# A change to a kernel

A Trainium2 kernel in Tile for eight cores. Each change is traced through the code before it is run; then its result is given, and at the end why.

## The inputs

From the reference program:

~~~python
kernel_name = 'mk_pixart_resid_d1_seqx_r2_48d257'
~~~

The reference program's inputs, by name, type and shape, before any split over the cores:

~~~text
x: bfloat16 [8, 512, 512]
ctx_1024: bfloat16 [8, 512, 512]
cond_1024: bfloat16 [8, 512]
L0_xcond_fusion_W: bfloat16 [512, 1024]
L0_xcond_fusion_b: bfloat16 [512]
L0_xcond_ln_gamma: bfloat16 [512]
L0_xcond_ln_beta: bfloat16 [512]
L0_ffn_W_fc: bfloat16 [2048, 512]
L0_ffn_ln_w: bfloat16 [2048]
L0_ffn_ln_b: bfloat16 [2048]
L0_ffn_W_proj: bfloat16 [512, 2048]
~~~

## The kernel

This version passes the check below.

~~~python
import concourse.bass as bass
import concourse.tile as tile
from concourse import mybir
from concourse.masks import make_identity
AF = mybir.ActivationFunctionType
ALU = mybir.AluOpType
BF = mybir.dt.bfloat16
F32 = mybir.dt.float32
ET = mybir.EngineType
MESH = ("core_a", "core_b", "hbm")
def input_shard_spec():
    return {
        "x": (MESH, None, None),
        "L0_xcond_fusion_W": (MESH, None),
        "L0_xcond_fusion_b": (MESH,),
        "L0_ffn_W_fc": (MESH, None),
        "L0_ffn_W_proj": (None, MESH),
        "L0_ffn_ln_w": (MESH,),
        "L0_ffn_ln_b": (MESH,),
    }
def kernel(tc, ins, outs):
    nc = tc.nc
    out = outs[0]
    x, ctx, cond = ins["x"], ins["ctx_1024"], ins["cond_1024"]
    gam, bet = ins["L0_xcond_ln_gamma"], ins["L0_xcond_ln_beta"]
    GROUPS = [list(range(8))]
    pid = nc.sync.partition_id()
    with tc.sbuf_pool(name="cst", bufs=1) as cst, \
            tc.sbuf_pool(name="sm", bufs=4) as sm, \
            tc.psum_pool(name="pu", bufs=1) as pu:
        wk_cm = tc.sbuf_pool(name="wka", bufs=2)
        wk = wk_cm.__enter__()
        def ps_bf(tag="prep", bufs=1):
            return pu.tile([128, 1024], BF, name=tag, bufs=bufs)
        def ps_f(tag="prep", bufs=1):
            return pu.tile([128, 512], F32, name=tag, bufs=bufs)
        def ps_u(d):
            return ps_f("u%d" % d, 2)
        x_sb = cst.tile([128, 4, 512], BF, name="x_sb")
        xv = x[0].rearrange("(t p) d -> p t d", p=128)
        nc.scalar.dma_start(out=x_sb[:, 0:2, :], in_=xv[:, 0:2, :])
        nc.sync.dma_start(out=x_sb[:, 2:4, :], in_=xv[:, 2:4, :])
        ctx0 = wk.tile([128, 4, 512], BF, name="big0", bufs=1)
        nc.scalar.dma_start(out=ctx0[:], in_=ctx[0].rearrange("(t p) i -> p t i", p=128))
        lA = pid // 4 + 1
        rowu = (pid % 4) * 128
        wall = cst.tile([128, 2, 512], BF, name="wall")
        gcol = cst.tile([128, 4], BF, name="gcol")
        bcol_ = cst.tile([128, 4], BF, name="bcol")
        c0row = cst.tile([128, 512], BF, name="c0row")
        gb2 = cst.tile([128, 512], BF, name="gb2")
        nc.gpsimd.memset(c0row[:], 0.0)
        nc.gpsimd.memset(gb2[:], 0.0)
        cbc = cst.tile([128, 3], BF, name="cbc")
        wfu = cst.tile([64, 2, 512], BF, name="wfu")
        fc_mine = cst.tile([128, 2, 512], BF, name="fc_mine")
        pr_mine = cst.tile([128, 4, 256], BF, name="pr_mine")
        lnw = cst.tile([128, 2], BF, name="lnw")
        lnb = cst.tile([128, 2], BF, name="lnb")
        def ld(o, i):
            nc.sync.dma_start(out=o, in_=i)
        ld(wall[:, 0, :], ctx[bass.ds(lA, 1), bass.ds(rowu, 128), :].rearrange("l p i -> p (l i)"))
        ld(gcol[:], gam.rearrange("(t p) -> p t", p=128))
        ld(c0row[0:1, :], cond[0:1, :])
        ld(fc_mine[:], ins["L0_ffn_W_fc"].rearrange("(t p) d -> p t d", p=128))
        ld(pr_mine[:], ins["L0_ffn_W_proj"].rearrange("(t p) h -> p t h", p=128))
        ld(wall[:, 1, :], ctx[3, bass.ds(rowu, 128), :])
        ld(wfu[:], ins["L0_xcond_fusion_W"].rearrange("p (l i) -> p l i", l=2))
        ld(bcol_[:], bet.rearrange("(t p) -> p t", p=128))
        ld(cbc[:, 0:1], cond[bass.ds(lA, 1), bass.ds(rowu, 128)].rearrange("l p -> p l"))
        ld(cbc[:, 1:2], cond[3:4, bass.ds(rowu, 128)].rearrange("l p -> p l"))
        ld(cbc[0:64, 2:3], ins["L0_xcond_fusion_b"].rearrange("(p o) -> p o", o=1))
        ld(gb2[0:1, :], gam.rearrange("(o h) -> o h", o=1))
        ld(gb2[1:2, :], bet.rearrange("(o h) -> o h", o=1))
        ld(lnw[:], ins["L0_ffn_ln_w"].rearrange("(t p) -> p t", p=128))
        ld(lnb[:], ins["L0_ffn_ln_b"].rearrange("(t p) -> p t", p=128))
        ident = cst.tile([128, 128], BF, name="ident")
        make_identity(nc, ident[:])
        identf = cst.tile([128, 128], F32, name="identf")
        ones = cst.tile([128, 512], BF, name="ones")
        nc.vector.memset(ones[:], 1.0)
        warm = sm.tile([128, 1], BF, name="warm", bufs=1)
        nc.scalar.activation(warm[:], ones[:, 0:1], AF.Sigmoid)
        wp = ps_f("res1")
        for _ in range(6):
            nc.tensor.matmul(wp[:], ones[:, 0:128], ones[:], start=True, stop=True)
        def keep_warm(n):
            for _ in range(n):
                nc.tensor.matmul(wp[:], ones[:, 0:128], ones[:], start=True, stop=True)
        def dummies(n):
            p = ps_f()
            for _ in range(n):
                nc.tensor.matmul(p[:], ones[:, 0:128], ones[:], start=True, stop=True)
        inv512 = cst.tile([128, 1], BF, name="inv512")
        nc.vector.memset(inv512[:], 1.0 / 512)
        inv2048 = cst.tile([128, 1], BF, name="inv2048")
        nc.vector.memset(inv2048[:], 1.0 / 2048)
        onesf = cst.tile([128, 128], F32, name="onesf")
        nc.gpsimd.memset(onesf[:], 1.0)
        mhalf = cst.tile([128, 8], F32, name="mhalf")
        nc.gpsimd.memset(mhalf[:], -0.5)
        dg = cst.tile([128, 4, 128], BF, name="dg")
        gf = cst.tile([128, 4], F32, name="gf")
        cT_m = cst.tile([128, 2, 4, 128], BF, name="cT_m")
        fu_m = cst.tile([128, 2, 4, 64], BF, name="fu_m")
        cTA = cst.tile([128, 8, 4, 128], BF, name="cTA")
        cTB = cst.tile([128, 8, 4, 128], BF, name="cTB")
        fusT = cst.tile([128, 8, 2, 4, 64], BF, name="fusT")
        brow0_m = cst.tile([2, 128], BF, name="brow0_m")
        brow0 = cst.tile([128, 8, 128], BF, name="brow0")
        brow_m = cst.tile([2, 192], BF, name="brow_m")
        brow = cst.tile([128, 8, 192], BF, name="brow")
        nc.gpsimd.memset(brow0[:], 0.0)
        nc.gpsimd.memset(brow[:], 0.0)
        nbt = {}
        for i in range(8):
            nbt[i] = cst.tile([128, 256], BF, name="nbt%d" % i)
        fcT_m = cst.tile([128, 4, 256], BF, name="fcT_m")
        fcT = cst.tile([128, 8, 4, 256], BF, name="fcT")
        prT_m = cst.tile([128, 2, 512], BF, name="prT_m")
        prT = cst.tile([128, 8, 2, 512], BF, name="prT")
        asum_m = cst.tile([128, 2], F32, name="asum_m")
        asum = cst.tile([128, 8, 2], F32, name="asum")
        cc_m = cst.tile([128, 4, 2], F32, name="cc_m")
        ccg = cst.tile([128, 8, 4, 2], F32, name="ccg")
        with tc.collective(replica_groups=GROUPS, sems=9,
                           shared_outs=[cTA[:], cTB[:], fusT[:], brow0[0:2], brow[0:2], fcT[:], prT[:], asum[:], ccg[:]]) as cc:
            S = cc.sems
            def gather(dst, src, pat, sem):
                cc.remote_dma_broadcast_einops(dst, src, remote_sem=sem, repeat=pat)
                cc.wait_inc(sem, 16, acquire=[dst])
            def rstd_of(var, n):
                ve = sm.tile([128, 4], F32, name="ve")
                nc.vector.tensor_scalar(ve[:, 0:n], var, 1e-5, None, ALU.add)
                rs = sm.tile([128, 4], F32, name="rs")
                nc.gpsimd.tensor_tensor(rs[:, 0:n], ve[:, 0:n], mhalf[:, 0:n], ALU.pow)
                return rs
            order = tc.manual_schedule(engines={ET.DVE, ET.Activation, ET.PE, ET.Pool})
            order.__enter__()
            idn = cst.tile([128, 128], BF, name="idn")
            cb = cst.tile([128, 3, 2], BF, name="cb")
            bt2 = cst.tile([128, 4, 2], BF, name="bt2")
            ng = cst.tile([128, 4], BF, name="ng")
            wT = wk.tile([128, 3, 512], BF, name="wT", bufs=1)
            W0 = cst.tile([128, 4, 512], BF, name="W0")
            c12 = cst.tile([128, 2, 512], F32, name="c12")
            xb = cst.tile([128, 4, 512], BF, name="xb")
            wb = cst.tile([128, 2, 2], BF, name="wb")
            lnwf = cst.tile([128, 2], F32, name="lnwf")
            th = cst.tile([128, 2], F32, name="th")
            nth = cst.tile([128, 2], F32, name="nth")
            st6 = sm.tile([128, 4, 6], F32, name="bst")
            mv = sm.tile([128, 4, 2], F32, name="mv")
            xn = wk.tile([128, 4, 512], BF, name="big1", bufs=1)
            xT = {c: cst.tile([128, 4, 256], BF, name="xT%d" % c) for c in range(2)}
            def bn(t):
                nc.vector.bn_stats(st6[:, t, :], x_sb[:, t, :])
                nc.vector.bn_aggr(mv[:, t, :], st6[:, t, :])
            def xnorm(t, rs):
                nc.vector.tensor_scalar(xn[:, t, :], x_sb[:, t, :], mv[:, t, 0:1], rs[:, t % 2:t % 2 + 1], ALU.subtract, ALU.mult)
            def w0_T(kp):
                p = ps_bf(("prep", "res0")[kp])
                for i in range(2):
                    for t in range(4):
                        nc.tensor.transpose(p[:, i * 512 + t * 128:i * 512 + (t + 1) * 128],
                                            ctx0[:, t, (kp * 2 + i) * 128:(kp * 2 + i + 1) * 128], ident[:])
                return p
            def xT_T(c):
                p = ps_bf("u1", 2)
                for k in range(4):
                    for t in range(2):
                        o = k * 256 + t * 128
                        nc.tensor.transpose(p[:, o:o + 128], xn[:, 2 * c + t, k * 128:(k + 1) * 128], ident[:])
                return p
            def row_T(u):
                p = ps_bf(("res0", "res0", "prep")[u])
                if u < 2:
                    for k in range(4):
                        nc.tensor.transpose(p[:, k * 128:(k + 1) * 128], wall[:, u, k * 128:(k + 1) * 128], ident[:])
                else:
                    for i in range(2):
                        for k in range(4):
                            o = (i * 4 + k) * 64
                            nc.tensor.transpose(p[:, o:o + 64], wfu[:, i, k * 128:(k + 1) * 128], ident[0:64, 0:64])
                return p
            bn(0)
            bn(1)
            rs01 = rstd_of(mv[:, 0:2, 1], 2)
            bn(2)
            xnorm(0, rs01)
            xnorm(1, rs01)
            bn(3)
            rs23 = rstd_of(mv[:, 2:4, 1], 2)
            pA, pB = w0_T(0), w0_T(1)
            nc.scalar.copy(W0[:, 0:2, :], pA[:])
            nc.vector.tensor_copy(W0[:, 2:4, :], pB[:])
            nc.gpsimd.tensor_copy(gf[:], gcol[:])
            for h in range(4):
                nc.gpsimd.tensor_scalar(dg[:, h, :], ident[:], gf[:, h:h + 1], None, ALU.mult)
            nc.gpsimd.tensor_scalar(ng[:], gcol[:], -1.0 / 512, None, ALU.mult)
            p = xT_T(0)
            nc.vector.tensor_copy(xT[0][:, 0:2, :], p[:, 0:512])
            nc.scalar.copy(xT[0][:, 2:4, :], p[:, 512:1024])
            keep_warm(2)
            xnorm(2, rs23)
            xnorm(3, rs23)
            p = row_T(0)
            nc.scalar.copy(wT[:, 0, :], p[:, 0:512])
            nc.gpsimd.memset(cb[:], 0.0)
            nc.gpsimd.memset(bt2[:], 0.0)
            nc.gpsimd.tensor_copy(cb[:, 0:2, 0], cbc[:, 0:2])
            nc.gpsimd.tensor_copy(cb[0:64, 2, 0:1], cbc[0:64, 2:3])
            nc.gpsimd.tensor_copy(bt2[:, :, 1], bcol_[:])
            def unit(u, dst):
                q = ps_f(("res1", "res0", "res1")[u])
                n, parts = (128, 1) if u < 2 else (64, 2)
                for i in range(parts):
                    o = i * 256
                    for k in range(4):
                        rhs = wT[:, u, o + k * n:o + (k + 1) * n].rearrange("p (o f) -> p o f", o=1).to_broadcast([128, 4, n])
                        nc.tensor.matmul(q[:, o:o + 4 * n], ng[:, k:k + 1].to_broadcast([128, 128]), rhs, start=(k == 0), stop=False)
                    for k in range(4):
                        sl = slice(o + k * n, o + (k + 1) * n)
                        nc.tensor.matmul(q[:, sl], dg[:, k, :], wT[:, u, sl], start=False, stop=(k == 3))
                nc.scalar.copy(dst, q[:])
            def bias_mm(o, u):
                nc.tensor.matmul(o, cb[:, u, :], ident[:], start=True, stop=False)
                for k in range(4):
                    nc.tensor.matmul(o, bt2[:, k, :], wT[:, u, k * 128:(k + 1) * 128], start=False, stop=(k == 3))
            def bias_row0():
                p = ps_f()
                bias_mm(p[0:2, 0:128], 0)
                nc.scalar.copy(brow0_m[:], p[0:2, 0:128])
            def bias_rows():
                p = ps_f()
                bias_mm(p[0:2, 0:128], 1)
                nc.tensor.matmul(p[0:2, 128:192], cb[0:64, 2, :], ident[0:64, 0:64], start=True, stop=False)
                for i in range(8):
                    nc.tensor.matmul(p[0:2, 128:192], bt2[:, i % 4, :], wT[:, 2, i * 64:(i + 1) * 64], start=False, stop=(i == 7))
                nc.scalar.copy(brow_m[:], p[0:2, 0:192])
            def abs_sum(k):
                w = (fc_mine, pr_mine)[k]
                junk = wk.tile([128, 1024], BF, name="qpos", bufs=1)
                nc.scalar.activation(junk[:], w[:], AF.Abs, accum_out=asum_m[:, k:k + 1])
            def identities():
                nc.gpsimd.tensor_copy(identf[:], ident[:])
                nc.gpsimd.tensor_scalar(idn[:], ident[:], -1.0, None, ALU.mult)
            def thresholds():
                as2 = sm.tile([128, 2], F32, name="as2")
                nc.vector.tensor_reduce(as2[:], asum[:].rearrange("p r f -> p f r"), mybir.AxisListType.X, ALU.add)
                thp = ps_f()
                nc.tensor.matmul(thp[:, 0:2], onesf[:], as2[:], start=True, stop=True)
                nc.vector.tensor_scalar(th[:], thp[:, 0:2], 0.5 / (2048 * 512), 0.5e-6, ALU.mult, ALU.add)
                nc.vector.tensor_scalar(th[:], th[:], 1.0 + 2.0 ** -22, None, ALU.mult)
                nc.vector.tensor_scalar(nth[:], th[:], -1.0, None, ALU.mult)
            sg = {}
            def tern(w, j):
                if j == 0:
                    sg[w] = wk.tile([128, 2, 512], BF, name="big%d" % w, bufs=1)
                src = (fc_mine, pr_mine)[w][:].rearrange("p a b -> p (a b)")[:, j * 512:(j + 1) * 512]
                gt = wk.tile([128, 512], BF, name="th_", bufs=3)
                nc.vector.tensor_scalar(gt[:], src, th[:, w:w + 1], None, ALU.is_gt)
                nc.vector.scalar_tensor_tensor(sg[w][:, j, :], src, nth[:, w:w + 1], gt[:], ALU.is_lt, ALU.subtract)
            def sgn_T(p, po, w, o):
                nc.tensor.matmul(p[:, po:po + 128], sg[w][:, o // 512, o % 512:o % 512 + 128], idn[:], start=True, stop=True)
            fcp = {}
            def fc_T(kp):
                p = fcp[kp] = ps_f()
                for k in range(2):
                    for t in range(2):
                        sgn_T(p, k * 256 + t * 128, 0, t * 512 + (kp * 2 + k) * 128)
            def fc_C(kp):
                nc.scalar.copy(fcT_m[:, kp * 2:kp * 2 + 2, :], fcp[kp][:])
            def ln_cols():
                nc.vector.tensor_copy(wb[:, :, 0], lnw[:])
                nc.vector.tensor_copy(wb[:, :, 1], lnb[:])
                nc.vector.tensor_copy(lnwf[:], lnw[:])
            prQd = {}
            prp = {}
            def pr_T(j):
                p = prp[j] = ps_f()
                for t in range(4):
                    sgn_T(p, t * 128, 1, t * 256 + j * 128)
            def pr_C(j):
                if j == 0:
                    prQd[0] = wk.tile([128, 2, 512], BF, name="qpos", bufs=1)
                nc.scalar.copy(prQd[0][:, j, :], prp[j][:])
                nc.scalar.mul(prT_m[:, j, :], prp[j][:], lnwf[:, j:j + 1])
            def cc_cols():
                ccp = ps_f()
                prQ = prQd[0]
                for dt in range(4):
                    for j in range(2):
                        nc.tensor.matmul(ccp[:, dt * 2:dt * 2 + 2], prQ[:, j, dt * 128:(dt + 1) * 128], wb[:, j, :], start=(j == 0), stop=(j == 1))
                nc.vector.tensor_copy(cc_m[:], ccp[:, 0:8])
            ccs = cst.tile([128, 8], F32, name="ccs")
            def c_row(q):
                if q == 0:
                    nc.vector.tensor_reduce(ccs[:], ccg[:].rearrange("p r j f -> p (j f) r"), mybir.AxisListType.X, ALU.add)
                bc = ps_f()
                for dt in range(4):
                    nc.tensor.matmul(bc[:, dt * 128:(dt + 1) * 128], ccs[:, dt * 2 + q:dt * 2 + q + 1].to_broadcast([128, 128]), identf[:], start=True, stop=True)
                nc.scalar.copy(c12[:, q, :], bc[:])
            fbt = {}
            def f_bias():
                p = ps_f()
                nc.tensor.matmul(p[:], ones[:, 0:128], brow[:, :, 128:192], start=True, stop=True)
                fbt[0] = wk.tile([128, 1, 512], BF, name="qpos", bufs=1)
                nc.scalar.copy(fbt[0][:, 0, :], p[:])
            def x_bias(q):
                sl = slice(2 * q, 2 * q + 2)
                nc.vector.tensor_tensor(xb[:, sl, :], x_sb[:, sl, :], fbt[0][:].to_broadcast([128, 2, 512]), ALU.add)
            inp = {(d, c): xT[c] for d in range(2) for c in range(2)}
            nbp = {}
            rfin, rsfin = {}, {}
            for d in range(2):
                rsfin[d] = cst.tile([128, 4], F32, name="rsf%d" % d)
            stt = pu.tile([128, 2, 256], F32, name="st", bufs=1)
            def wcol(l, k, h):
                if l == 0:
                    return W0[:, k, h * 128:(h + 1) * 128]
                if l == 3:
                    return cTB[:, h, k, :]
                return cTA[:, (l - 1) * 4 + h, k, :]
            def bcol(l, h):
                if l == 3:
                    return brow[:, h, 0:128]
                return brow0[:, (l - 1) * 4 + h, :]
            steps = {}
            class Step:
                def __init__(self, i):
                    self.i = i
                    self.l, self.ci, self.d = i // 4, (i % 4) // 2, i % 2
                    self.c = self.ci if self.d == 0 else 1 - self.ci
                    self.own_gates = i < 2 or i >= 4
                    self.gt = {} if self.own_gates else steps[3 - i].gt
                    self.u, self.sc, self.sq = {}, {}, {}
                def g_pe(self, hp, i):
                    l, d, c = self.l, self.d, self.c
                    if i == 0:
                        self.u[hp] = ps_u(d)
                    h = hp * 2 + i
                    us = self.u[hp][:, i * 256:(i + 1) * 256]
                    brw = c0row[:, h * 128:(h + 1) * 128] if l == 0 else bcol(l, h)
                    nc.tensor.matmul(us, brw, ones[:, 0:256], start=True, stop=False)
                    for k in range(4):
                        nc.tensor.matmul(us, wcol(l, k, h), inp[d, c][:, k, :], start=False, stop=(k == 3))
                def g_act(self, hp):
                    self.g_at(hp)
                    self.g_z(hp)
                def g_at(self, hp):
                    u = self.u[hp]
                    a_t = wk.tile([128, 512], F32, name="a_t", bufs=8)
                    b_t = wk.tile([128, 512], BF, name="b_t", bufs=8)
                    th_ = wk.tile([128, 512], BF, name="th_", bufs=3)
                    nc.scalar.activation(a_t[:], u[:], AF.Sigmoid, scale=-1.0)
                    nc.scalar.activation(th_[:], u[:], AF.Tanh)
                    self.gt[hp] = [a_t, b_t, th_, None]
                def g_z(self, hp):
                    if hp == 0:
                        z = wk.tile([128, 512], BF, name="z")
                        nc.scalar.activation(z[:], self.u[hp][:], AF.Sigmoid)
                        self.gt[hp][3] = z
                def d_max(self, hp):
                    a_t = self.gt[hp][0]
                    nc.vector.tensor_scalar(a_t[:], a_t[:], 1e-8, None, ALU.max)
                def d_mul(self, hp):
                    a_t, b_t, th_, z = self.gt[hp]
                    if hp == 0:
                        (nc.vector if self.i < 2 else nc.gpsimd).tensor_tensor(b_t[:], z[:], th_[:], ALU.mult)
                    else:
                        nc.vector.scalar_tensor_tensor(b_t[:], a_t[:], 1.0, th_[:], ALU.subtract, ALU.mult)
                def scan(self, hp, i):
                    l, d = self.l, self.d
                    a_t, b_t = self.gt[hp][0:2]
                    if hp == 0 and i == 0:
                        pool = cst if l == 3 else wk
                        self.r = pool.tile([128, 4, 256], BF, name="r%d%d%s" % (d, self.c, "f" if l == 3 else ""))
                    if i == 0:
                        self.sc[hp] = self.r[:, hp * 2:hp * 2 + 2, :] if l == 0 else wk.tile([128, 2, 256], BF, name="sc", bufs=6)
                    last = 255 if d == 0 else 0
                    init = 0.0 if self.ci == 0 else steps[self.i - 2].sc[hp][:, i, last:last + 1]
                    op1 = ALU.add if hp == 0 else ALU.subtract
                    dst, a, b = self.sc[hp][:, i, :], a_t[:, i * 256:(i + 1) * 256], b_t[:, i * 256:(i + 1) * 256]
                    if d == 1:
                        dst, a, b = dst[:, ::-1], a[:, ::-1], b[:, ::-1]
                    nc.vector.tensor_tensor_scan(dst, a, b, init, ALU.mult, op1)
                def r_pe(self, hp):
                    if self.l == 0:
                        return
                    d, c = self.d, self.c
                    self.rp = ps_f("res%d" % d)
                    nc.tensor.matmul(self.rp[:], ident[:], self.sc[hp][:].rearrange("p a b -> p (a b)"), start=True, stop=False)
                    for i in range(2):
                        h = hp * 2 + i
                        sl = slice(i * 256, (i + 1) * 256)
                        nc.tensor.matmul(self.rp[:, sl], dg[:, h, :], self.tin[:, h, :], start=False, stop=False)
                        nc.tensor.matmul(self.rp[:, sl], gb2[:, h * 128:(h + 1) * 128], self.nbin[:], start=False, stop=(i == 1))
                def r_act(self, hp):
                    if self.l == 3:
                        rfin[self.d, self.c] = self.r
                    if self.l > 0:
                        nc.scalar.copy(self.r[:, hp * 2:hp * 2 + 2, :], self.rp[:])
                    self.sq[hp] = wk.tile([128, 2, 256], BF, name="sq", bufs=6)
                    rr_ = self.r[:, hp * 2:hp * 2 + 2, :]
                    if self.i * 2 + hp in (1, 3, 5, 7, 28, 29, 30):
                        nc.scalar.activation(self.sq[hp][:], rr_, AF.Square)
                    else:
                        nc.gpsimd.tensor_tensor(self.sq[hp][:], rr_, rr_, ALU.mult)
                def stats(self):
                    st = stt[:, self.d, :]
                    for sb in range(2):
                        bl = slice(sb * 128, (sb + 1) * 128)
                        for k in range(4):
                            nc.tensor.matmul(st[:, sb:sb + 1], self.r[:, k, bl], inv512[:], start=(k == 0), stop=(k == 3))
                        for k in range(4):
                            nc.tensor.matmul(st[:, 2 + sb:3 + sb], self.sq[k // 2][:, k % 2, bl], inv512[:], start=(k == 0), stop=(k == 3))
                def t_ss(self):
                    self.ss = sm.tile([128, 4], F32, name="ss")
                    nc.vector.tensor_copy(self.ss[:], stt[:, self.d, 0:4])
                def t_m2(self):
                    self.m2 = sm.tile([128, 2], F32, name="m2")
                    nc.vector.tensor_tensor(self.m2[:], self.ss[:, 0:2], self.ss[:, 0:2], ALU.mult)
                def t_ve(self):
                    ve = sm.tile([128, 2], F32, name="vs")
                    nc.vector.scalar_tensor_tensor(ve[:], self.ss[:, 2:4], 1e-5, self.m2[:], ALU.add, ALU.subtract)
                    if self.l == 3:
                        nc.gpsimd.tensor_tensor(rsfin[self.d][:, 2 * self.c:2 * self.c + 2], ve[:], mhalf[:, 0:2], ALU.pow)
                        return
                    self.AB = sm.tile([128, 2, 3], BF, name="AB")
                    nc.gpsimd.memset(self.AB[:, :, 2], 1.0)
                    nc.gpsimd.tensor_tensor(self.AB[:, :, 0], ve[:], mhalf[:, 0:2], ALU.pow)
                def t_ab(self):
                    if self.l == 3:
                        return
                    nc.vector.scalar_tensor_tensor(self.AB[:, :, 1], self.ss[:, 0:2], -1.0, self.AB[:, :, 0], ALU.mult, ALU.mult)
                def t_bc(self):
                    if self.l == 3:
                        return
                    for sb in range(2):
                        nc.tensor.matmul(stt[:, self.d, sb * 128:(sb + 1) * 128], self.AB[:, sb, 0:1].to_broadcast([128, 128]), ident[:], start=True, stop=True)
                def t_bcs(self):
                    if self.l == 3:
                        return
                    self.bcs = wk.tile([128, 1, 256], BF, name="bcs", bufs=4)
                    nc.scalar.copy(self.bcs[:, 0, :], stt[:, self.d, :])
                def t_t(self):
                    if self.l == 3:
                        return
                    tt = wk.tile([128, 4, 256], BF, name="t%d%d" % (self.d, self.c))
                    nc.vector.tensor_tensor(tt[:], self.r[:], self.bcs[:].to_broadcast([128, 4, 256]), ALU.mult)
                    inp[self.d, self.c] = tt
                def t_nrow(self):
                    if self.l == 3:
                        return
                    for sb in range(2):
                        nc.tensor.matmul(stt[0:2, self.d, sb * 128:(sb + 1) * 128], self.AB[:, sb, 1:3], ident[:], start=True, stop=True)
                def t_nb(self):
                    if self.l == 3:
                        return
                    nb = nbt[(self.d * 2 + self.c) * 2 + self.l % 2]
                    nc.scalar.copy(nb[0:2, :], stt[0:2, self.d, :])
                    nbp[self.d, self.c] = nb
            def get(i):
                return steps.get(i)
            def rows12():
                p1, p2 = row_T(1), row_T(2)
                nc.scalar.copy(wT[:, 1, :], p1[:, 0:512])
                nc.scalar.copy(wT[:, 2, :], p2[:, 0:512])
            extra = {
                1: [lambda: rows12(), lambda: unit(1, cT_m[:, 1, :, :]), lambda: abs_sum(0)],
                2: [lambda: abs_sum(1), lambda: identities(), lambda: ln_cols(), lambda: bias_rows()],
                3: [lambda: unit(2, fu_m[:])],
                4: [lambda: thresholds()],
                5: [lambda: tern(1, 0)],
                6: [lambda: tern(1, 1)],
                7: [lambda: pr_T(0)],
                8: [lambda: pr_T(1), lambda: tern(0, 0)],
                9: [lambda: cc_cols(), lambda: tern(0, 1)],
                10: [lambda: fc_T(0)],
                11: [lambda: fc_T(1)],
                12: [lambda: f_bias()],
                13: [lambda: x_bias(1)],
            }
            acts = {8: lambda: pr_C(0), 9: lambda: pr_C(1), 11: lambda: fc_C(0), 12: lambda: fc_C(1)}
            mid = {
                1: lambda: dummies(6),
                2: lambda: dummies(4),
                3: lambda: (gather(asum[:], asum_m[:], "R p f -> S p R f", S[4]),
                            gather(cTB[:], cT_m[:, 1, :, :], "R p k f -> S p R k f", S[1])),
                4: lambda: gather(brow[0:2, :, :], brow_m[:], "R p f -> S p R f", S[3]),
                5: lambda: gather(fusT[:], fu_m[:], "R p l k f -> S p R l k f", S[2]),
                10: lambda: gather(prT[:], prT_m[:], "R p j f -> S p R j f", S[6]),
                11: lambda: gather(ccg[:], cc_m[:], "R p j f -> S p R j f", S[7]),
                13: lambda: gather(fcT[:], fcT_m[:], "R p k f -> S p R k f", S[5]),
            }
            S0 = steps[0] = Step(0)
            S0.g_pe(0, 0)
            S0.g_pe(0, 1)
            S0.g_act(0)
            p = xT_T(1)
            S0.d_max(0)
            nc.vector.tensor_copy(xT[1][:, 0:2, :], p[:, 0:512])
            nc.vector.tensor_copy(xT[1][:, 2:4, :], p[:, 512:1024])
            S0.g_pe(1, 0)
            S0.g_pe(1, 1)
            S0.g_act(1)
            unit(0, cT_m[:, 0, :, :])
            gather(cTA[:], cT_m[:, 0, :, :], "R p k f -> S p R k f", S[0])
            for i in range(8):
                nc.gpsimd.memset(nbt[i][:], 0.0)
            for i in range(15):
                A, B, C = steps[i], get(i - 1), get(i - 2)
                N = None
                if i + 1 < 16:
                    steps[i + 1] = Step(i + 1)
                    N = steps[i + 1] if steps[i + 1].own_gates else None
                    if steps[i + 1].l > 0:
                        steps[i + 1].tin, steps[i + 1].nbin = inp[steps[i + 1].d, steps[i + 1].c], nbp[steps[i + 1].d, steps[i + 1].c]
                M = mid.get(i)
                if B:
                    B.r_pe(1)
                if A.own_gates and i:
                    A.d_max(0)
                if C:
                    C.t_ss()
                if A.own_gates and i < 2:
                    A.d_mul(0)
                if N:
                    N.g_pe(0, 0)
                    N.g_pe(0, 1)
                if i == 0:
                    bias_row0()
                A.scan(0, 0)
                if C:
                    C.t_m2()
                A.scan(0, 1)
                if C:
                    C.t_ve()
                if B:
                    B.r_act(1)
                if A.own_gates:
                    A.d_mul(1)
                    A.d_max(1)
                if C:
                    C.t_ab()
                    C.t_bc()
                A.r_pe(0)
                if N:
                    N.g_at(0)
                if C:
                    C.t_bcs()
                if N:
                    N.g_z(0)
                    if i:
                        N.d_mul(0)
                if i in acts:
                    acts[i]()
                A.scan(1, 0)
                if C:
                    C.t_t()
                A.scan(1, 1)
                if N:
                    N.g_pe(1, 0)
                if C:
                    C.t_nrow()
                if N:
                    N.g_pe(1, 1)
                if B:
                    B.stats()
                A.r_act(0)
                if i == 0:
                    gather(brow0[0:2, :, :], brow0_m[:], "R p f -> S p R f", S[8])
                if M:
                    M()
                if C:
                    C.t_nb()
                if N:
                    N.g_act(1)
                for f in extra.get(i, ()):
                    f()
        A, B = steps[15], steps[14]
        X2 = {}
        x2T, acc, fp = {}, {}, {}
        g = {1: [cTA[:, 0:4].rearrange("p a k f -> p (a k f)").rearrange("p (h s) -> p h s", h=8),
                 cTA[:, 4:8].rearrange("p a k f -> p (a k f)").rearrange("p (h s) -> p h s", h=8)],
             0: [t[:].rearrange("p a f -> p (a f)").rearrange("p (h s) -> p h s", h=8) for t in (W0, x_sb)]}
        for s_, t in ((1, fc_mine[:].rearrange("p a f -> p (a f)")), (0, pr_mine[:].rearrange("p a f -> p (a f)"))):
            x2T[s_] = t.rearrange("p (k s) -> p k s", k=4)
        xn2v = cT_m[:].rearrange("p a k f -> p (a k f)")
        def x2(t):
            return X2[t // 2][:, t % 2, :]
        def f_pe(d, t, tag, bufs=2):
            f = ps_f(tag, bufs)
            fp[d, t] = f
            for k in range(4):
                nc.tensor.matmul(f[:], rfin[d, t // 2][:, k, (t % 2) * 128:(t % 2 + 1) * 128], fusT[:, :, d, k, :], start=(k == 0), stop=(k == 3))
        def f_st(d, t, first):
            nc.vector.scalar_tensor_tensor(x2(t), fp[d, t][:], rsfin[d][:, t:t + 1], xb[:, t, :] if first else x2(t), ALU.mult, ALU.add)
        nrm = {}
        def bnx(t):
            st6 = sm.tile([128, 6], F32, name="bst2")
            mv = sm.tile([128, 2], F32, name="mv2")
            nc.vector.bn_stats(st6[:], x2(t))
            nc.vector.bn_aggr(mv[:], st6[:])
            nrm[t] = (mv, rstd_of(mv[:, 1:2], 1))
        def xn2(t):
            mv, rs = nrm[t]
            nc.vector.tensor_scalar(xn2v[:, (t % 2) * 512:(t % 2 + 1) * 512], x2(t), mv[:, 0:1], rs[:, 0:1], ALU.subtract, ALU.mult)
            nc.gpsimd.tensor_tensor(x2(t), x2(t), c12[:, 1, :], ALU.add)
        def x2_T(t, tag):
            p = ps_bf(tag)
            for k in range(4):
                o = (t % 2) * 512 + k * 128
                nc.tensor.transpose(p[:, k * 128:(k + 1) * 128], xn2v[:, o:o + 128], ident[:])
            nc.scalar.copy(x2T[t // 2][:, :, (t % 2) * 128:(t % 2 + 1) * 128], p[:, 0:512])
        def ffn1_h(s, hg, ip):
            gg = g[s][hg // 2][:, hg % 2 * 4:hg % 2 * 4 + 4, :]
            u = pu.tile([128, 2, 256], F32, name="u%d" % ip, bufs=2)
            for i in range(2):
                h = hg * 4 + ip * 2 + i
                for k in range(4):
                    nc.tensor.matmul(u[:, i, :], fcT[:, h // 2, k, (h % 2) * 128:(h % 2 + 1) * 128], x2T[s][:, k, :], start=(k == 0), stop=(k == 3))
            nc.scalar.activation(gg[:, ip * 2:ip * 2 + 2, :], u[:], AF.Gelu)
        def ffn1(s, hg):
            gg = g[s][hg // 2][:, hg % 2 * 4:hg % 2 * 4 + 4, :]
            ffn1_h(s, hg, 0)
            ffn1_h(s, hg, 1)
            if hg == 0:
                acc[s] = (wk.tile([128, 4, 256], BF, name="t0%d" % s), wk.tile([128, 4, 256], BF, name="t1%d" % s))
                nc.scalar.activation(acc[s][1][:], gg, AF.Square)
        def ffn1_acc(s, hg):
            gg = g[s][hg // 2][:, hg % 2 * 4:hg % 2 * 4 + 4, :]
            accg, accq = acc[s]
            sq = wk.tile([128, 4, 256], BF, name="r0%d" % (hg % 2))
            nc.scalar.activation(sq[:], gg, AF.Square)
            nc.vector.tensor_tensor(accg[:], g[s][0][:, 0:4, :] if hg == 1 else accg[:], gg, ALU.add)
            nc.vector.tensor_tensor(accq[:], accq[:], sq[:], ALU.add)
        nr = {}
        def ffn_stats(s):
            accg, accq = acc[s]
            st = ps_f()
            for b in range(2):
                for q, a_ in enumerate((accg, accq)):
                    for k in range(4):
                        nc.tensor.matmul(st[:, q * 2 + b:q * 2 + b + 1], a_[:, k, b * 128:(b + 1) * 128], inv2048[:], start=(k == 0), stop=(k == 3))
            nm = sm.tile([128, 2], F32, name="nm")
            nc.vector.tensor_scalar(nm[:], st[:, 0:2], -1.0, None, ALU.mult)
            m2 = sm.tile([128, 2], F32, name="m2b")
            nc.vector.tensor_tensor(m2[:], nm[:], nm[:], ALU.mult)
            ve = sm.tile([128, 2], F32, name="veb")
            nc.vector.scalar_tensor_tensor(ve[:], st[:, 2:4], 1e-5, m2[:], ALU.add, ALU.subtract)
            rr = sm.tile([128, 2], F32, name="rrb")
            nc.gpsimd.tensor_tensor(rr[:], ve[:], mhalf[:, 0:2], ALU.pow)
            nr[s] = (nm, rr)
        for q in (1, 0):
            X2[q] = wk.tile([128, 2, 512], F32, name="big%d" % q, bufs=1)
        P = steps[13]
        B.r_pe(1)
        A.d_max(0)
        P.t_ss()
        A.scan(0, 0)
        P.t_m2()
        B.r_act(1)
        A.scan(0, 1)
        P.t_ve()
        f_pe(1, 2, "u1")
        f_pe(1, 3, "u1")
        A.r_pe(0)
        B.stats()
        A.d_mul(1)
        A.d_max(1)
        f_pe(0, 2, "u0")
        f_pe(0, 3, "u0")
        B.t_ss()
        f_st(1, 2, True)
        B.t_m2()
        f_st(1, 3, True)
        B.t_ve()
        A.r_act(0)
        nc.scalar.activation(warm[:], A.sq[0][:, 0, 0:1], AF.Gelu)
        A.scan(1, 0)
        f_st(0, 2, False)
        f_st(0, 3, False)
        bnx(2)
        bnx(3)
        f_pe(0, 0, "u1")
        f_pe(0, 1, "u1")
        c_row(0)
        c_row(1)
        xn2(2)
        xn2(3)
        A.scan(1, 1)
        x2_T(2, "res0")
        x2_T(3, "res0")
        A.r_pe(1)
        A.r_act(1)
        x_bias(0)
        f_st(0, 0, True)
        f_st(0, 1, True)
        ffn1(1, 0)
        A.stats()
        A.t_ss()
        A.t_m2()
        A.t_ve()
        ffn1(1, 1)
        f_pe(1, 0, "res0", 1)
        f_pe(1, 1, "res1", 1)
        f_st(1, 0, False)
        bnx(0)
        f_st(1, 1, False)
        bnx(1)
        xn2(0)
        xn2(1)
        ffn1_acc(1, 1)
        ffn1(1, 2)
        ffn1_acc(1, 2)
        ffn1_h(1, 3, 0)
        x2_T(0, "res0")
        x2_T(1, "res1")
        ffn1_h(1, 3, 1)
        ffn1_acc(1, 3)
        ffn1(0, 0)
        ffn_stats(1)
        ffn1(0, 1)
        ffn1_acc(0, 1)
        ffn1(0, 2)
        ffn1_acc(0, 2)
        ffn1(0, 3)
        ffn1_acc(0, 3)
        order.__exit__(None, None, None)
        fcf = fcT[:].rearrange("p r k f -> p (r k f)")
        ogv = {2: fusT[:].rearrange("p r l k f -> p r (l k f)"), 3: cTB[:].rearrange("p r k f -> p r (k f)"),
               0: fcf[:, 0:4096].rearrange("p (r f) -> p r f", r=8), 1: fcf[:, 4096:8192].rearrange("p (r f) -> p r f", r=8)}
        with tc.collective(replica_groups=GROUPS, sems=4, shared_outs=[fusT[:], cTB[:], fcT[:]]) as cc:
            S = cc.sems
            for n, t in enumerate((2, 3, 0, 1)):
                s, tb = t // 2, t % 2
                nm, rr = nr[s]
                o = ps_u(t % 2)
                for h in range(16):
                    nc.tensor.matmul(o[:], g[s][h // 8][:, h % 8, tb * 128:(tb + 1) * 128], prT[:, h // 2, h % 2, :], start=(h == 0), stop=(h == 15))
                if n == 0:
                    ffn_stats(0)
                t1 = wk.tile([128, 512], F32, name="a_t", bufs=8)
                om = xT[s][:, tb * 2:tb * 2 + 2, :].rearrange("p a f -> p (a f)")
                nc.vector.scalar_tensor_tensor(t1[:], c12[:, 0, :], nm[:, tb:tb + 1], o[:], ALU.mult, ALU.add)
                nc.vector.scalar_tensor_tensor(om, t1[:], rr[:, tb:tb + 1], x2(t), ALU.mult, ALU.add)
                cc.remote_dma_broadcast_einops(ogv[t], om, remote_sem=S[t], repeat="R p f -> S p R f")
                cc.wait_inc(S[t], 16, acquire=[ogv[t]])
                eng = nc.sync if t % 2 == 0 else nc.scalar
                eng.dma_start(out=out[:, t * 128:(t + 1) * 128, :].rearrange("b p d -> p b d"), in_=ogv[t])
        wk_cm.__exit__(None, None, None)
~~~

## The check

Each version is built for the chip and then run in the instruction-level simulator with its race detector on. The run must end, and the outputs must be finite and agree with the reference within bounds. A version can fail by a data race, a semaphore race, a deadlock, NaN or inf, wrong values, a read of memory that it has not written, or a refusal by the build. The simulator fills memory that was never written with NaN and refuses most reads of bytes that still belong to an earlier tile. Tile gives a tile its slot at its first write; tiles of one tag take their slots in the order in which the code first writes them, while other ready work may be reordered; a deadlock over slots is found when the kernel is built. The race detector takes semaphore waits and drains, with what follows from them, as order. Queue order serves between TensorE's matmuls and transposes, except in the row-tile case below; on another engine it does not order a compute instruction's write after an earlier compute instruction's read, whatever the distance. It also counts as data races, when nothing orders them, two engines on one PSUM bank and 32-partition quadrant, reads included; two matmuls from different row tiles of one tiling mode into one bank and quadrant; and two Pool instructions in which different Q7 cores both read or both write the same 16 partitions, the cores being counted from each operand's start partition. A wait on an engine's compute instruction covers its earlier compute instructions. Most reads of SBUF or PSUM bytes last written under another tensor's name are refused, padding included.

## Change 1, to the kernel above

~~~diff
--- before.py
+++ after.py
@@ -123,8 +123,10 @@
         asum = cst.tile([128, 8, 2], F32, name="asum")
         cc_m = cst.tile([128, 4, 2], F32, name="cc_m")
         ccg = cst.tile([128, 8, 4, 2], F32, name="ccg")
-        with tc.collective(replica_groups=GROUPS, sems=9,
-                           shared_outs=[cTA[:], cTB[:], fusT[:], brow0[0:2], brow[0:2], fcT[:], prT[:], asum[:], ccg[:]]) as cc:
+        cc_cm = tc.collective(replica_groups=GROUPS, sems=9,
+                              shared_outs=[cTA[:], cTB[:], fusT[:], brow0[0:2], brow[0:2], fcT[:], prT[:], asum[:], ccg[:]])
+        cc = cc_cm.__enter__()
+        if True:
             S = cc.sems
             def gather(dst, src, pat, sem):
                 cc.remote_dma_broadcast_einops(dst, src, remote_sem=sem, repeat=pat)
@@ -244,7 +246,7 @@
                 nc.scalar.activation(junk[:], w[:], AF.Abs, accum_out=asum_m[:, k:k + 1])
             def identities():
                 nc.gpsimd.tensor_copy(identf[:], ident[:])
-                nc.gpsimd.tensor_scalar(idn[:], ident[:], -1.0, None, ALU.mult)
+                nc.gpsimd.tensor_scalar(idn[:], ident[:], 0.5, None, ALU.mult)
             def thresholds():
                 as2 = sm.tile([128, 2], F32, name="as2")
                 nc.vector.tensor_reduce(as2[:], asum[:].rearrange("p r f -> p f r"), mybir.AxisListType.X, ALU.add)
@@ -254,15 +256,15 @@
                 nc.vector.tensor_scalar(th[:], th[:], 1.0 + 2.0 ** -22, None, ALU.mult)
                 nc.vector.tensor_scalar(nth[:], th[:], -1.0, None, ALU.mult)
             sg = {}
-            def tern(w, j):
-                if j == 0:
-                    sg[w] = wk.tile([128, 2, 512], BF, name="big%d" % w, bufs=1)
-                src = (fc_mine, pr_mine)[w][:].rearrange("p a b -> p (a b)")[:, j * 512:(j + 1) * 512]
-                gt = wk.tile([128, 512], BF, name="th_", bufs=3)
-                nc.vector.tensor_scalar(gt[:], src, th[:, w:w + 1], None, ALU.is_gt)
-                nc.vector.scalar_tensor_tensor(sg[w][:, j, :], src, nth[:, w:w + 1], gt[:], ALU.is_lt, ALU.subtract)
+            def signs(w, i, j):
+                if i == 0 and j == 0:
+                    sg[w] = wk.tile([128, 2, 1024], BF, name="big%d" % w, bufs=1)
+                src = (fc_mine, pr_mine)[w]
+                sl = slice(j * 512, (j + 1) * 512)
+                nc.scalar.activation(sg[w][:, i, sl], src[:].rearrange("p a b -> p (a b)")[:, sl], AF.Sign, bias=(nth, th)[i][:, w:w + 1])
             def sgn_T(p, po, w, o):
-                nc.tensor.matmul(p[:, po:po + 128], sg[w][:, o // 512, o % 512:o % 512 + 128], idn[:], start=True, stop=True)
+                for i in range(2):
+                    nc.tensor.matmul(p[:, po:po + 128], sg[w][:, i, o:o + 128], idn[:], start=(i == 0), stop=(i == 1))
             fcp = {}
             def fc_T(kp):
                 p = fcp[kp] = ps_f()
@@ -285,7 +287,8 @@
                 if j == 0:
                     prQd[0] = wk.tile([128, 2, 512], BF, name="qpos", bufs=1)
                 nc.scalar.copy(prQd[0][:, j, :], prp[j][:])
-                nc.scalar.mul(prT_m[:, j, :], prp[j][:], lnwf[:, j:j + 1])
+            def pr_M(j):
+                nc.scalar.mul(prT_m[:, j, :], prQd[0][:, j, :], lnwf[:, j:j + 1])
             def cc_cols():
                 ccp = ps_f()
                 prQ = prQd[0]
@@ -397,10 +400,14 @@
                         nc.tensor.matmul(self.rp[:, sl], dg[:, h, :], self.tin[:, h, :], start=False, stop=False)
                         nc.tensor.matmul(self.rp[:, sl], gb2[:, h * 128:(h + 1) * 128], self.nbin[:], start=False, stop=(i == 1))
                 def r_act(self, hp):
+                    self.r_cp(hp)
+                    self.r_sq(hp)
+                def r_cp(self, hp):
                     if self.l == 3:
                         rfin[self.d, self.c] = self.r
                     if self.l > 0:
                         nc.scalar.copy(self.r[:, hp * 2:hp * 2 + 2, :], self.rp[:])
+                def r_sq(self, hp):
                     self.sq[hp] = wk.tile([128, 2, 256], BF, name="sq", bufs=6)
                     rr_ = self.r[:, hp * 2:hp * 2 + 2, :]
                     if self.i * 2 + hp in (1, 3, 5, 7, 28, 29, 30):
@@ -469,30 +476,25 @@
                 nc.scalar.copy(wT[:, 2, :], p2[:, 0:512])
             extra = {
                 1: [lambda: rows12(), lambda: unit(1, cT_m[:, 1, :, :]), lambda: abs_sum(0)],
-                2: [lambda: abs_sum(1), lambda: identities(), lambda: ln_cols(), lambda: bias_rows()],
-                3: [lambda: unit(2, fu_m[:])],
-                4: [lambda: thresholds()],
-                5: [lambda: tern(1, 0)],
-                6: [lambda: tern(1, 1)],
-                7: [lambda: pr_T(0)],
-                8: [lambda: pr_T(1), lambda: tern(0, 0)],
-                9: [lambda: cc_cols(), lambda: tern(0, 1)],
-                10: [lambda: fc_T(0)],
-                11: [lambda: fc_T(1)],
-                12: [lambda: f_bias()],
-                13: [lambda: x_bias(1)],
+                2: [lambda: identities(), lambda: ln_cols(), lambda: dummies(2), lambda: abs_sum(1)],
+                3: [lambda: bias_rows()],
+                4: [lambda: thresholds(), lambda: unit(2, fu_m[:])],
+                8: [lambda: fc_T(0)],
+                9: [lambda: fc_T(1)],
+                12: [lambda: pr_T(0)],
+                13: [lambda: pr_T(1)],
+                14: [lambda: f_bias(), lambda: x_bias(1)],
             }
-            acts = {8: lambda: pr_C(0), 9: lambda: pr_C(1), 11: lambda: fc_C(0), 12: lambda: fc_C(1)}
+            acts = {5: lambda: signs(0, 0, 0), 6: lambda: signs(0, 1, 0), 7: lambda: signs(0, 0, 1), 8: lambda: signs(0, 1, 1),
+                    9: lambda: fc_C(0), 10: lambda: fc_C(1),
+                    11: lambda: signs(1, 1, 0), 12: lambda: signs(1, 1, 1), 13: lambda: pr_C(0), 14: lambda: pr_C(1)}
+            late = {10: lambda: signs(1, 0, 0), 11: lambda: signs(1, 0, 1), 13: lambda: pr_M(0), 14: lambda: pr_M(1)}
             mid = {
-                1: lambda: dummies(6),
-                2: lambda: dummies(4),
                 3: lambda: (gather(asum[:], asum_m[:], "R p f -> S p R f", S[4]),
                             gather(cTB[:], cT_m[:, 1, :, :], "R p k f -> S p R k f", S[1])),
                 4: lambda: gather(brow[0:2, :, :], brow_m[:], "R p f -> S p R f", S[3]),
                 5: lambda: gather(fusT[:], fu_m[:], "R p l k f -> S p R l k f", S[2]),
-                10: lambda: gather(prT[:], prT_m[:], "R p j f -> S p R j f", S[6]),
-                11: lambda: gather(ccg[:], cc_m[:], "R p j f -> S p R j f", S[7]),
-                13: lambda: gather(fcT[:], fcT_m[:], "R p k f -> S p R k f", S[5]),
+                11: lambda: gather(fcT[:], fcT_m[:], "R p k f -> S p R k f", S[5]),
             }
             S0 = steps[0] = Step(0)
             S0.g_pe(0, 0)
@@ -539,44 +541,46 @@
                     C.t_ve()
                 if B:
                     B.r_act(1)
+                if i in acts:
+                    acts[i]()
                 if A.own_gates:
                     A.d_mul(1)
                     A.d_max(1)
                 if C:
                     C.t_ab()
-                    C.t_bc()
                 A.r_pe(0)
                 if N:
                     N.g_at(0)
                 if C:
+                    C.t_bc()
                     C.t_bcs()
                 if N:
+                    N.g_pe(1, 0)
                     N.g_z(0)
                     if i:
                         N.d_mul(0)
-                if i in acts:
-                    acts[i]()
+                A.r_cp(0)
+                A.r_sq(0)
+                if i == 0:
+                    gather(brow0[0:2, :, :], brow0_m[:], "R p f -> S p R f", S[8])
+                if M:
+                    M()
                 A.scan(1, 0)
+                A.scan(1, 1)
                 if C:
                     C.t_t()
-                A.scan(1, 1)
-                if N:
-                    N.g_pe(1, 0)
-                if C:
-                    C.t_nrow()
                 if N:
                     N.g_pe(1, 1)
                 if B:
                     B.stats()
-                A.r_act(0)
-                if i == 0:
-                    gather(brow0[0:2, :, :], brow0_m[:], "R p f -> S p R f", S[8])
-                if M:
-                    M()
+                if C:
+                    C.t_nrow()
+                if N:
+                    N.g_act(1)
                 if C:
                     C.t_nb()
-                if N:
-                    N.g_act(1)
+                if i in late:
+                    late[i]()
                 for f in extra.get(i, ()):
                     f()
         A, B = steps[15], steps[14]
@@ -607,7 +611,6 @@
         def xn2(t):
             mv, rs = nrm[t]
             nc.vector.tensor_scalar(xn2v[:, (t % 2) * 512:(t % 2 + 1) * 512], x2(t), mv[:, 0:1], rs[:, 0:1], ALU.subtract, ALU.mult)
-            nc.gpsimd.tensor_tensor(x2(t), x2(t), c12[:, 1, :], ALU.add)
         def x2_T(t, tag):
             p = ps_bf(tag)
             for k in range(4):
@@ -686,13 +689,14 @@
         bnx(3)
         f_pe(0, 0, "u1")
         f_pe(0, 1, "u1")
-        c_row(0)
-        c_row(1)
+        cc_cols()
+        gather(prT[:], prT_m[:], "R p j f -> S p R j f", S[6])
         xn2(2)
         xn2(3)
         A.scan(1, 1)
         x2_T(2, "res0")
         x2_T(3, "res0")
+        gather(ccg[:], cc_m[:], "R p j f -> S p R j f", S[7])
         A.r_pe(1)
         A.r_act(1)
         x_bias(0)
@@ -720,6 +724,11 @@
         x2_T(1, "res1")
         ffn1_h(1, 3, 1)
         ffn1_acc(1, 3)
+        cc_cm.__exit__(None, None, None)
+        c_row(0)
+        c_row(1)
+        for t in (2, 3, 0, 1):
+            nc.gpsimd.tensor_tensor(x2(t), x2(t), c12[:, 1, :], ALU.add)
         ffn1(0, 0)
         ffn_stats(1)
         ffn1(0, 1)
~~~

### Trace

1. The diff, in order.
 - The first collective is entered by hand (`cc_cm`) and exited in the tail, before `c_row(0)`.
 - `idn` becomes 0.5 times identity.
 - `tern` becomes `signs`, on ScalarE, with `sg[w]` as [128,2,1024] BF under tags big0/big1; `sgn_T` becomes two accumulating matmuls.
 - `pr_C` loses its second op, which becomes `pr_M`, reading `prQd[0]` (tag qpos, bufs=1).
 - `r_act` splits into `r_cp` and `r_sq`.
 - The `extra`/`acts`/`mid` tables are retimed and `late` is added. `f_bias` and `x_bias(1)` move to trip 14.
 - The loop body is reordered (`acts` earlier; `g_pe(1,0)`, `t_bc`, `t_nrow`, `r_cp`, `t_t` moved).
 - `xn2` loses its Pool add, which is done after the `c_row` calls.
 - `cc_cols` and the prT and ccg gathers move to the tail.

2. Do the signs give the same ternary values? `bias=(nth, th)[i]` makes sign(w-th) for i=0 and sign(w+th) for i=1. For w above th the sum is 2, in between 0, below -2; times 0.5 that is 1, 0, -1. The old form gave lt minus gt, then times -1, which is the same. An exact tie would give one half, but `th` is scaled by `1.0 + 2.0 ** -22`. Bias is a [128,1] F32 column, legal for an ACTIVATE. The values agree.

3. `sg` size and slots. 2·1024·2 = 4096 bytes per partition, equal to ctx0 and xn (4·512·2) and X2 (2·512·4). No growth. `sg[0]` is created at `acts[5]`, `sg[1]` at `late[10]` with i=0, j=0, before `acts[11]` uses i=1. The X2 tiles are first written by `f_st` in the tail, after `pr_T(1)` in trip 13 reads `sg[1]` and `fc_T(1)` in trip 9 reads `sg[0]`. Both tags hand over in program order.

4. Are both halves of `sg` written before the transposes? fc: (0,0) at 5, (1,0) at 6, (0,1) at 7, (1,1) at 8, then `fc_T(0)` in extra 8, after acts 8. pr: late 10, acts 11, late 11, acts 12, then `pr_T(0)` in extra 12. The offsets `o` reach at most 896+128 = 1024. Thresholds come in extra 4, before acts 5. Closed.

5. PSUM tag prep, bufs=1. `fc_T(0)` in extra 8 is read by `fc_C(0)` in acts 9, before `fc_T(1)`; `fc_C(1)` is acts 10. `pr_T(0)` extra 12, `pr_C(0)` acts 13, `pr_T(1)` extra 13, `pr_C(1)` acts 14, then `f_bias` in extra 14. Each tile is read before the next is written, up to here. In `sgn_T` the pair start/stop runs on one column range and completes before the next range starts, so a cleared bit on another range costs nothing.

6. Loop order of the stt users. In a trip, C and B have different d (i-2 and i-1). `t_bc`, `t_bcs`, `t_nrow` and `t_nb` of C stay in that order, and `AB` is written by `t_ab` earlier. `B.stats` writes the other half of the tile. `N.g_pe(1,0)` takes the second slot of u tag d while `u[0]` holds the first; `g_z(0)` follows. With bufs=2 that fits, since the previous step of that d has already had its gates read. No reversed wait is visible.

7. Tag qpos, bufs=1, in pool wk. Tiles in first-write order: junk of `abs_sum(0)` (extra 1), junk of `abs_sum(1)` (extra 2), `prQd[0]` (`pr_C(0)`, acts 13), `fbt[0]` (`f_bias`, extra 14). Does each one's last reader come before the next one's first write? The junk tiles have no later reader. `prQd[0]` is read by `pr_M(0)` in late 13, `pr_M(1)` in late 14, and by `nc.tensor.matmul(ccp[:, dt * 2:dt * 2 + 2], prQ[:, j, dt * 128:(dt + 1) * 128], ...)` in `cc_cols()`. That call has moved to the tail, after `f_pe(0, 1, "u1")`.

8. Trip 14 does run, as the loop is `range(15)`. Its extra calls `f_bias()`, whose `nc.scalar.copy(fbt[0][:, 0, :], p[:])` is the first write of `fbt[0]`. That write needs the only qpos slot, still owned by `prQd[0]` until the `cc_cols` matmuls have read it. So ScalarE's copy waits on TensorE's `cc_cols`.

9. Can `cc_cols` run first? The manual schedule holds DVE, Activation, PE and Pool to code order. `cc_cols` allocates `ccp = ps_f()`, tag prep, one buffer; its predecessor there is the `p` of `f_bias`, whose reader is that same ScalarE copy. So `cc_cols` waits for the copy and the copy waits for `cc_cols`: a cycle of two.

10. A second cycle exists without prep. `x_bias(1)` on VectorE reads `fbt[0]` and precedes `A.scan(0, 0)` of step 15 in VectorE order. TensorE's `A.r_pe(0)` needs that scan and precedes `cc_cols` in TensorE order. Even a spare prep bank would leave the kernel stuck. In the version before, `cc_cols` ran in trip 9 and `f_bias` in trip 12, so the slot was free.

11. Remaining places. `prT_m` is complete after late 14, before its gather; `cc_m` is written before the ccg gather. `fcT_m` is complete at acts 10, before mid 11. `c12[:, 1, :]` is now added after both `c_row` calls, and `x2(t)` is next read in the output phase, with `xn2` already past. In the second collective fusT, cTB and fcT are reused after the first one's exit. How the builder treats an exit inside the manual schedule is not printed; nothing rests on it.

12. Weighing. The arithmetic and the other tags hold. The qpos handover from `prQd[0]` to `fbt[0]` is crossed by the moved `cc_cols`, on every schedule the fixed order allows, and such a slot cycle is found while building, before any value exists. The forecast is a deadlock.

Verdict before the run: it deadlocks (chance of passing: 3 in 100).

### Result

The version deadlocked.

~~~text
concourse.bass_interp.DeadlockException: Deadlock detected!
Tile qpos_1765 (needed by I-1766, InstTensorCopy from kernel.py::312) is waiting for a slot of tag 'qpos' (without tag= or offset=, a tile's tag is its name) of pool 'wka' (bufs=1); all of that tag's slots are held by qpos_1599.
If the tiles on a line above must be live at the same time, raise bufs= for their tag or give some of them another tag.
Core 0, ins I-1767, InstTensorTensor from kernel.py::315 deadlocked waiting for instruction I-1766, InstTensorCopy from kernel.py::312 to complete in instruction I-1767
Core 0, ins I-1776, InstTensorScalarPtr from kernel.py::369 deadlocked waiting for instruction I-1767, InstTensorTensor from kernel.py::315 to start in instruction I-1776
Core 0, ins I-1778, InstTensorCopy from kernel.py::427 deadlocked waiting for instruction I-1776, InstTensorScalarPtr from kernel.py::369 to start in instruction I-1778
Core 0, ins I-1781, InstTensorScalarPtr from kernel.py::390 deadlocked waiting for instruction I-1776, InstTensorScalarPtr from kernel.py::369 to complete in instruction I-1781
Core 0, ins I-1781, InstTensorScalarPtr from kernel.py::390 deadlocked waiting for instruction I-1778, InstTensorCopy from kernel.py::427 to start in instruction I-1781
Core 0, ins I-1783, InstTensorTensor from kernel.py::430 deadlocked waiting for instruction I-1778, InstTensorCopy from kernel.py::427 to complete in instruction I-1783
Core 0, ins I-1783, InstTensorTensor from kernel.py::430 deadlocked waiting for instruction I-1781, InstTensorScalarPtr from kernel.py::390 to start in instruction I-1783
Core 0, ins I-1784, InstTensorCopy from kernel.py::409 deadlocked waiting for instruction I-1766, InstTensorCopy from kernel.py::312 to start in instruction I-1784
Core 0, ins I-1786, InstActivation from kernel.py::414 deadlocked waiting for instruction I-1784, InstTensorCopy from kernel.py::409 to complete in instruction I-1786
Core 0, ins I-1787, InstTensorScalarPtr from concourse/ke
~~~

## Trying a fix

Steps 7 to 9 found it: the waiting tile qpos_1765 is `fbt[0]`, first written by I-1766, the ScalarE copy of `f_bias`, and the holder qpos_1599 is `prQd[0]`, whose last reader is the `cc_cols` call moved into the tail.

~~~diff
--- before.py
+++ after.py
@@ -484,5 +484,5 @@
                 12: [lambda: pr_T(0)],
                 13: [lambda: pr_T(1)],
-                14: [lambda: f_bias(), lambda: x_bias(1)],
+                14: [lambda: cc_cols(), lambda: f_bias(), lambda: x_bias(1)],
             }
             acts = {5: lambda: signs(0, 0, 0), 6: lambda: signs(0, 1, 0), 7: lambda: signs(0, 0, 1), 8: lambda: signs(0, 1, 1),
@@ -690,5 +690,4 @@
         f_pe(0, 0, "u1")
         f_pe(0, 1, "u1")
-        cc_cols()
         gather(prT[:], prT_m[:], "R p j f -> S p R j f", S[6])
         xn2(2)
~~~

`pr_C(1)` and `pr_M(1)` of trip 14 precede `cc_cols`, whose matmuls free the qpos slot before `f_bias` writes it. Tag prep passes from `prp[1]` to `ccp` to the bias tile, each read first. No space is added. The gathers stay in the tail. The remaining risk is the later exit of the first collective, with `cTA` and `cT_m` rewritten before it; the traced dependencies should cover both, so a pass is likely. Chance of passing: 85 in 100.

The patched version passed the check.

The run confirms that the slot handover was the fault and that the later exit of the first collective passes in the simulator; the patched version was not run on a chip. The patch cures the fault for the check. It gives up one part of the change, `cc_cols()` in the tail, and leaves both gathers there. A separate tag for `fbt[0]` would be another place to mend, at 1024 bytes per partition.

## Why change 1 failed

A tag with `bufs=1` gives its slot to the next tile only after the last access to the tile holding it. The rule comes from how Tile allots slots at first writes, and the manual schedule leaves no other order to escape by. In the original kernel `cc_cols` stood in trip 9 and `f_bias` in trip 12, which kept the shared tag safe.

On a chip. The build stops while the instructions are being ordered, so no program exists and nothing reaches a chip.

The trace in hindsight. Steps 7 and 8 decided it and hold. Steps 9 and 10 give two ways the wait closes; their links through `cc_cols` rest on code order.

One inexact step: step 6, "`AB` is written by `t_ab` earlier". `t_ab` writes only `self.AB[:, :, 1]`; columns 0, which `t_bc` reads, and 2 are written in `t_ve` by `nc.gpsimd`. The order still holds, since `t_ve` comes first.

Step 11 left the later collective exit open; the patched version keeps it and passed.

To carry over. When the last reader of a `bufs=1` tile moves later under a fixed engine order, list every other tile of that tag in order of first write. Check that no later first write precedes the moved reader on a path leading to it.
